# A change to a kernel

A Trainium2 kernel in raw Bass. Each change is traced through the code before it is run; then its result is given, and at the end why.

## The inputs

From the reference program:

~~~python
kernel_name = 'mk_prb_d4_jaxref_r8_e63c30'
~~~

The reference program's inputs, by name, type and shape:

~~~text
L0_attn_x: float32 [4, 1024, 128]
L0_attn_W: float32 [128, 128]
L0_attn_bias: float32 [128]
L0_ffn_W_r: float32 [128, 128]
L0_ffn_W_k: float32 [128, 128]
L0_ffn_W_v: float32 [128, 128]
L0_ffn_mu_r: float32 [128]
L0_ffn_mu_k: float32 [128]
L1_attn_qkv: float32 [128, 3, 16, 64]
L1_attn_out_w: float32 [16, 64, 128]
L1_attn_rpe_bias: float32 [16, 256]
L1_ffn_gate_w: float32 [128, 8]
L1_ffn_gate_b: float32 [8]
L1_ffn_w1: float32 [8, 128, 512]
L1_ffn_b1: float32 [8, 512]
L1_ffn_w2: float32 [8, 512, 128]
L1_ffn_b2: float32 [8, 128]
L1_ffn_ln_g: float32 [128]
L1_ffn_ln_b: float32 [128]
L2_attn_Wq: float32 [128, 128]
L2_attn_Wk: float32 [128, 128]
L2_attn_Wv: float32 [128, 128]
L2_attn_Wo: float32 [128, 128]
L2_ffn_router_w: float32 [128, 8]
L2_ffn_router_b: float32 [8]
L2_ffn_w1: float32 [8, 128, 512]
L2_ffn_b1: float32 [8, 512]
L2_ffn_w2: float32 [8, 512, 128]
L2_ffn_b2: float32 [8, 128]
L2_ffn_ow1: float32 [128, 512]
L2_ffn_ob1: float32 [512]
L2_ffn_ow2: float32 [512, 128]
L2_ffn_ob2: float32 [128]
L3_attn_conv_w: float32 [128, 1, 3]
L3_attn_maa_x: float32 [128]
L3_attn_maa_w: float32 [128]
L3_attn_maa_k: float32 [128]
L3_attn_maa_v: float32 [128]
L3_attn_maa_r: float32 [128]
L3_attn_maa_g: float32 [128]
L3_attn_maa_w1: float32 [128, 160]
L3_attn_maa_w2: float32 [5, 32, 128]
L3_attn_time_decay: float32 [128]
L3_attn_decay_w1: float32 [128, 64]
L3_attn_decay_w2: float32 [64, 128]
L3_attn_Wr: float32 [128, 128]
L3_attn_Wk: float32 [128, 128]
L3_attn_Wv: float32 [128, 128]
L3_attn_Wg: float32 [128, 128]
L3_attn_Wo: float32 [128, 128]
L3_attn_ln_w: float32 [128]
L3_attn_ln_b: float32 [128]
L3_attn_gate_w: float32 [128, 128]
L3_attn_gate_b: float32 [128]
L3_ffn_W_r: float32 [128, 128]
L3_ffn_W_k: float32 [128, 128]
L3_ffn_W_v: float32 [128, 128]
L3_ffn_mu_r: float32 [128]
L3_ffn_mu_k: float32 [128]
~~~

## The kernel

This version passes the check below. Parts that the changes do not touch are left out, as marked.

~~~python
import concourse.bass as bass
from concourse import mybir
from contextlib import ExitStack
import numpy as np
F32 = mybir.dt.float32
BF16 = mybir.dt.bfloat16
U32 = mybir.dt.uint32
I32 = mybir.dt.int32
ALU = mybir.AluOpType
ACT = mybir.ActivationFunctionType
AX = mybir.AxisListType
P = 128
B, T = 4, 1024
N = B * T
NT = N // P
TT = T // P
CH = 512
CT = CH // P
# ... lines 19 to 23 left out
    def sb(self, name, shape, dt=F32):
        return self.ctx.enter_context(self.nc.sbuf_tensor(f"{self.tag}_{name}", shape, dt))
    def ps(self, name, shape=(P, CH), dt=F32):
        return self.ctx.enter_context(self.nc.psum_tensor(f"{self.tag}_{name}", list(shape), dt))
    def sem(self, name):
        s = self.nc.alloc_semaphore(f"{self.tag}_{name}")
        self.sems.append(s)
        return s
# ... lines 32 to 35 left out
def load_columns(sp, sem, dst, src, lo=0, hi=None):
    hi = hi or src.shape[1]
    cuts = list(range(lo, hi, 2048)) + [hi]
# ... lines 39 to 42 left out
    ph = Phase(nc, "init")
    loaded, made = ph.sem("loaded"), ph.sem("made")
    small_in, blank, scanned, filled, cut = (ph.sem(n) for n in ("smallin", "blank", "scanned", "filled", "cut"))
    K = P - 1
    H, S = 16, 256
# ... lines 48 to 106 left out
def layernorm(nc, G, tag, loads=None):
    ph = Phase(nc, tag)
    X, XNT = G["X"], G["XNT"]
    stats = ph.sb("stats", [P, NT, 6])
    mean, half, sq, m2, var, sd, rstd = (ph.sb(n, [P, NT]) for n in ("mean", "half", "sq", "m2", "var", "sd", "rstd"))
    XR = G["XR"]
# ... lines 113 to 146 left out
            def scaled(h):
                dve.wait_ge(rstd_done, h + 1)
                for c in range(h * H // CT, (h + 1) * H // CT):
                    for n in range(c * CT, (c + 1) * CT):
                        ins = scale(dve, n)
                    ins.then_inc(xn_dve, 1)
# ... lines 153 to 185 left out
def channel_mix(nc, G, tag, wr, wk, wv, mu_r, mu_k, attn=None):
    ph = Phase(nc, tag)
    X, XNT = G["X"], G["XNT"]
    NC = NT // CT
    NV = 1 if attn else 2
    dx, xr, xk, sig, kr, k2, prod, delta = (ph.sb(n, [P, 2, CH]) for n in ("dx", "xr", "xk", "sig", "kr", "k2", "prod", "delta"))
# ... lines 192 to 200 left out
        ph.sem(n) for n in names)
    def tokens(c, by):
        return XNT[:, c // 2, by + c % 2 * CH:by + (c % 2 + 1) * CH]
# ... lines 204 to 206 left out
            def mix(c):
                s = c % 2
                dve.tensor_tensor(dx[:, s, :], tokens(c, 1), tokens(c, 0), ALU.subtract).then_inc(dx_done, 1)
                if c >= 2:
                    dve.wait_ge(rk_done, c - 1)
                dve.wait_ge(dx_done, c + 1)
                dve.scalar_tensor_tensor(xr[:, s, :], dx[:, s, :], mu_r, tokens(c, 0), ALU.mult, ALU.add)
                dve.scalar_tensor_tensor(xk[:, s, :], dx[:, s, :], mu_k, tokens(c, 0), ALU.mult, ALU.add).then_inc(mixed, 1)
# ... lines 215 to 260 left out
            def first(c):
                s = c % 2
                pe.wait_ge(mixed, c + 1)
                if c >= 2:
                    pe.wait_ge(relu_done, c - 1)
                    pe.wait_ge(sig_done, c - 1)
                pe.matmul(psk[s][:, :], wk, xk[:, s, :], start=True, stop=True)
                pe.matmul(psr[s][:, :], wr, xr[:, s, :], start=True, stop=True).then_inc(rk_done, 1)
                if attn:
                    if c >= 2:
                        pe.wait_ge(delta_done, c - 1)
                    pe.matmul(psa[s][:, :], wc[:, :], tokens(c, 1), start=True, stop=True)
            def second(c):
                s = c % 2
                pe.wait_ge(k2_done, c + 1)
                if c >= NV:
                    pe.wait_ge(delta_done, c - NV + 1)
                pe.matmul(psv[c % NV][:, :], wv, k2[:, s, :], start=True, stop=True).then_inc(v_done, 1)
            def turn(c):
                s = c % 2
                pe.wait_ge(delta_done, c + 1)
                if c >= NV:
                    pe.wait_ge(x_done, c - NV + 1)
                for k in range(CT):
                    ins = pe.transpose(pst[c % NV][:, k * P:(k + 1) * P], delta[:, s, k * P:(k + 1) * P], G["ident"][:, :])
                ins.then_inc(tr_done, 1)
# ... lines 287 to 300 left out
def attention(nc, G, tag, wq_all, wk_all, wv_all, wo_all, tab, scale, w1, w2, trips, sp_extra, pool_extra, join=None):
    ph = Phase(nc, tag)
    X, XNT = G["X"], G["XNT"]
    XR = G["XR"][:, :, :].rearrange("p n d -> p (n d)")
# ... lines 305 to 309 left out
    IT = NG * B
# ... lines 311 to 331 left out
    pair = ph.ps("B", (P, HG, CH))
# ... lines 333 to 336 left out
    pP = ph.ps("P")
# ... lines 338 to 341 left out
    t_ps, t_sb_a, t_sb_d, pv_ps, o_sb, y_ps, x_sb = (
        ph.sem(n) for n in ("tps", "tsba", "tsbd", "pvps", "osb", "yps", "xsb"))
# ... lines 344 to 356 left out
        lo, hi = keys(step % E, c)
# ... lines 358 to 373 left out
    with nc.Block() as block:
# ... lines 375 to 389 left out
        def _(pool):
# ... lines 391 to 405 left out
            for it in range(IT):
                g, b = divmod(it, B)
                this, after = (slice((g0 + n) * P, (g0 + n + 1) * P) for n in (g, g + 1))
# ... lines 409 to 430 left out
        def _(pe):
# ... lines 432 to 458 left out
            def output(bank, p, j):
                for t, i in enumerate(TILES[j]):
                    ins = pe.matmul(bank[:, t * P:(t + 1) * P], mU[p % 2][:, i * P:(i + 1) * P], wo[:, :], start=True, stop=True)
                ins.then_inc(y_ps, 1)
# ... lines 463 to 513 left out
            def turn(step, r):
                pe.wait_ge(n_sb, step * 4 + (2, 4, 4)[r])
                if r == 0 and step + 1 < ALL:
                    pe.wait_ge(s_sb, (step + 1) * R + 2 * HG)
                elif r == 0:
                    pe.wait_ge(t_sb_a, (step - 1) * BY_ACT + 1)
                    pe.wait_ge(t_sb_d, (step - 1) * BY_DVE + 1)
                elif r == 2 and step + 2 >= ALL:
                    pe.wait_ge(s_sb, ALL * R)
                    pe.wait_ge(t_sb_d, step * BY_DVE)
                blocks = [(r, k) for k in range(TT)] if r < 2 else [(0, TT), (1, TT)]
                for j, (u, k) in enumerate(blocks):
                    for h in range(2):
                        rows = slice(h * QH, (h + 1) * QH)
                        ins = pe.transpose(pT[r][h][:, j * QH:(j + 1) * QH], units[step % 3][u][rows, k * P:(k + 1) * P],
                                           G["ident"][rows, rows])
                ins.then_inc(t_ps, 1)
# ... lines 531 to 679 left out
        def _(dve):
# ... lines 681 to 685 left out
            def bias(step, c, u):
# ... lines 687 to 692 left out
                L = (tile_of(e, c) + 1) * P
                lo, hi = keys(e, c)
                first, end = L - 1 - lo, L - hi - 1
# ... lines 696 to 764 left out
def alibi_attention(nc, G, V9, qstack, kstack, w1, w2, ybuf, R):
    ph = Phase(nc, "a2")
    HU = V9.shape[2]
    IT = V9.shape[1]
# ... lines 769 to 772 left out
    NS = 3
    mix = G["XR"][:, :, :].rearrange("p a b -> p (a b)").rearrange("p (i t c) -> p i t c", i=IT, t=TT)
# ... lines 775 to 809 left out
    e_ps, e_sb, weighed, o_sb, r_inv = (ph.sem(n) for n in ("eps", "esb", "weighed", "osb", "rinvs"))
    combined = ph.sem("combined")
    def ahead(it, n, turn):
        if turn and n in (OUT1, OUT0):
            return None
        half, first_n, without = (0, 0, OUT1) if n < MAXIMA else (1, MAXIMA, OUT0)
# ... lines 816 to 820 left out
        for i, lo, hi in banks[k]:
# ... lines 822 to 855 left out
    with nc.Block() as block:
        @block.gpsimd
        def _(pool):
# ... lines 859 to 870 left out
            for it in range(IT):
# ... lines 872 to 881 left out
                for t in range(it * NT // IT, (it + 1) * NT // IT):
                    place = bass.IndirectOffsetOnAxis(ap=R["place"][:, t:t + 1], axis=0)
# ... lines 884 to 918 left out
        def _(pe):
            def first(it, at_pair):
# ... lines 921 to 950 left out
            def second(it, q):
# ... lines 952 to 1089 left out
def alibi_out(nc, G, wo, R):
    ph = Phase(nc, "a2o")
    X = G["X"]
    mix = G["XR"][:, :, :].rearrange("p a b -> p (a b)").rearrange("p (i t c) -> p i t c", i=4 * B, t=TT)
    rows = ph.sb("rows", [P, 2, CT, 4, 32])
# ... lines 1095 to 1097 left out
    r_sb, t_ps, t_sb, y_ps, y_sb = (ph.sem(n) for n in ("rsb", "tps", "tsb", "yps", "ysb"))
    chunks = NT // CT
    with nc.Block() as block:
        @block.tensor
        def _(pe):
            def turn(c):
                if c >= 2:
                    pe.wait_ge(t_sb, c - 1)
                pe.wait_ge(r_sb, c + 1)
                for j in range(CT):
                    ins = pe.transpose(pT[c % 2][:, j * P:(j + 1) * P],
                                       rows[:, c % 2, j, :, :].rearrange("p g d -> p (g d)"), G["ident"][:, :])
                ins.then_inc(t_ps, 1)
# ... lines 1111 to 1145 left out
def moe_route(nc, G, gw, gb, R):
    ph = Phase(nc, "f1r")
    XNT, XR = G["XNT"], G["XR"]
# ... lines 1149 to 1160 left out
    count, first = ph.sb("count", [P, E]), ph.sb("first", [P, E])
# ... lines 1162 to 1167 left out
        ph.sem(n) for n in ("const", "own", "biassb", "biasps", "lgps", "bothsb", "cntps", "difsb", "exsb"))
    ends_sb, ends_ps, past_sb, eid_ps, rows_out = (
        ph.sem(n) for n in ("endssb", "endsps", "pastsb", "eidps", "rowsout"))
# ... lines 1171 to 1220 left out
            dve.tensor_scalar(dg[:, :], G["ident"][0:E, 0:E], gb, None, ALU.mult).then_inc(bias_sb, 1)
# ... lines 1222 to 1274 left out
def moe_tiles(nc, G, w12, b2, R):
    ph = Phase(nc, "f1t")
# ... lines 1277 to 1293 left out
        ph.sem(n) for n in ("wok", "bok", "xps", "xsb", "up", "gelu", "down", "sumsb", "ysb", "spreadps", "spreadsb"))
    with nc.Block() as block:
# ... lines 1296 to 1321 left out
        def _(pe):
            def turn(t):
                if t % 8 == 0:
                    pe.wait_ge(rows_in[t // 8], 16)
                if t >= 2:
                    pe.wait_ge(x_sb, t - 1)
                pe.transpose(pX[t % 2][:, :], xs[:, t, 0:P], G["ident"][:, :]).then_inc(x_ps, 1)
# ... lines 1329 to 1396 left out
def routing(nc, G, layer):
    W, TL = P + 1, 2 * NT + 8
    def sb(name, shape, dt):
        return layer.enter_context(nc.sbuf_tensor("f1" + name, shape, dt))
# ... lines 1401 to 1403 left out
    R["rows"] = nc.dram_tensor("f1_rows", [N, P], F32).ap()
# ... lines 1405 to 1425 left out
def collect(G, R, wts, join):
    def fetch(sp):
        G["in2_n"] = load_columns(sp, G["in2"], G["WB"], wts[1])
        join["load"](sp)
    def gather(pool, k):
        c, t = divmod(k, NT)
        place = bass.IndirectOffsetOnAxis(ap=R["slot"][:, c, t:t + 1], axis=0)
        if c == 0:
            pool.indirect_dma_start(out=R["acc"][:, t, :], out_offset=None, in_=R["outs"][:, :], in_offset=place)\
                .then_inc(R["gathered"], 16)
        else:
            if t == 0:
                pool.wait_ge(R["gathered"], 16 * NT)
            pool.indirect_dma_start(out=R["acc"][:, t, :], out_offset=None, in_=R["outs"][:, :], in_offset=place,
                                    compute_op=ALU.add).then_inc(R["joined"], 16)
    return fetch, gather
def moe_join(nc, G, rows, R, free):
    X, acc = G["X"], R["acc"]
    used = [0]
    def carve(n):
        lo, used[0] = used[0], used[0] + n
# ... lines 1447 to 1450 left out
    mean, half, sq, m2, var, sd, rstd, shift = (carve(NT) for _ in range(8))
# ... lines 1452 to 1517 left out
def front(nc, G, rw, rb, w1, b1, w2, b2, ow1, ob1, ow2, rows, buf, ybuf, wq, wk, wv, V9, qstack, kstack, scale, R):
    ph = Phase(nc, "f2")
    X, XNT, XR = G["X"], G["XNT"], G["XR"]
# ... lines 1521 to 1526 left out
        lo, used[0] = used[0], used[0] + n
# ... lines 1528 to 1542 left out
        ph.sb(n, [P, NT]) for n in ("eid", "rank", "valid", "inval", "spare", "slot", "scf", "gaf", "tmp"))
# ... lines 1544 to 1552 left out
        ph.sem(n) for n in ("biassb", "biasps", "lgps", "own", "onehot", "cntps", "slots"))
    o_up, o_relu, o_down, o_sum, o_add = (ph.sem(n) for n in ("oup", "orelu", "odown", "osum", "oadd"))
    v_ps, v_sb, j_ps, j_high, j_rest, j_mid, j_low = (
        ph.sem(n) for n in ("vps", "vsb", "jps", "jhigh", "jrest", "jmid", "jlow"))
    parts_out = [ph.sem(f"partsout{n}") for n in range(NP)]
    bt_ps, bt_sb, up, act_up, dve_up, down, act_down, yt_ps, yt_sb = (
        ph.sem(n) for n in ("btps", "btsb", "up", "actup", "dveup", "down", "actdown", "ytps", "ytsb"))
# ... lines 1560 to 1568 left out
    with nc.Block() as block:
        @block.sync
        def _(sp):
# ... lines 1572 to 1576 left out
            for j in range(1, JOBS, 2):
                b, s, _, place = job(j)
# ... lines 1579 to 1610 left out
        def _(pe):
# ... lines 1612 to 1702 left out
            def turn(n):
                group = groups[n]
                pe.wait_ge(act_down, ready(group))
                if n < 2:
                    pe.wait_ge(bt_sb, len(groups))
                else:
                    pe.wait_ge(yt_sb, n - 1)
                for t in group:
                    ins = pe.transpose(pS[n % 2][:, (t - group[0]) * P:(t - group[0] + 1) * P], yT[:, t * P:(t + 1) * P],
                                       G["ident"][:, :])
                ins.then_inc(yt_ps, 1)
# ... lines 1714 to 1725 left out
        def _(act):
# ... lines 1727 to 1738 left out
            def high(j):
                b, s, half, place = job(j)
# ... lines 1741 to 1743 left out
                act.activation(parts[:, place, 0, half * CH:(half + 1) * CH], pS[j % 2][:, :], ACT.Copy,
                               scale=(scale, 1.0)[s]).then_inc(j_high, 1)
            def output(e):
                act.wait_ge(down, e + 1)
                act.activation(yT[:, e * CAP:(e + 1) * CAP], pY[e % 2][:, 0:CAP], ACT.Identity,
                               bias=b2[:, e:e + 1]).then_inc(act_down, 1)
# ... lines 1750 to 1770 left out
        def _(dve):
# ... lines 1772 to 1789 left out
            def split(j):
                b, s, half, place = job(j)
# ... lines 1792 to 1802 left out
            dve.tensor_scalar(dg[:, :], G["ident"][0:E, 0:E], rb, None, ALU.mult).then_inc(bias_sb, 1)
# ... lines 1804 to 1871 left out
def wkv(nc, G, tag, w, mixer, spare, out):
    ph = Phase(nc, tag)
    X, XNT = G["X"], G["XNT"]
    HK = 8
    GN_EPS = 1e-5 * 64
    NS = B * HK
# ... lines 1878 to 1882 left out
    r, k, dec, g, gate, xv, dx = (tile(n, True) for n in ("r", "k", "dec", "g", "gate", "xv", "dx"))
    ca, cc, x5, t5a, xw, xk, xr, xg = (tile(n) for n in ("ca", "cc", "x5", "t5a", "xw", "xk", "xr", "xg"))
    yg, yc, sq, rs = (tile(n) for n in ("yg", "yc", "sq", "rs"))
# ... lines 1886 to 1889 left out
    t5b, td = ph.sb("t5b", [64, CH]), ph.sb("td", [P, CH])
    warm = ph.sb("warm", [P, 1])
    eps, centre, less = ph.sb("geps", [P, 1]), ph.sb("centre", [P, P]), ph.sb("less", [P, 1])
    pV = kv = [ph.ps(f"V{i}", (P, T)) for i in range(2)]
    pY = ph.ps("Y", (P, T))
# ... lines 1895 to 1918 stand in the diff
    NEXT = {0: ((("t5a", 0),), (("t5a", 1),), (("t5b", 0),)),
            1: ((("m_w", 0), ("m_v", 0)),),
            2: ((("m_w", 1), ("m_v", 1)),),
            3: ((("d1", 0),), (("d2", 0), ("d2", 1))),
            4: ((("m_k", 0), ("m_r", 0)),),
            5: ((("gate", 0),), (("gate", 1),), (("k", 0),), (("m_k", 1), ("m_r", 1))),
# ... lines 1925 to 1939 stand in the diff
            ring += [key for group in products(b, v) for key in group]
    ring += [(kind, B - 1, h) for kind in ("cen", "var", "out") for h in range(2)]
    place = {key: n for n, key in enumerate(ring)}
# ... lines 1943 to 1948 stand in the diff
    def shifted(b, h, by):
        return XNT[:, b, by + h * CH:by + (h + 1) * CH]
    with nc.Block() as block:
        @block.sync
        def _(sp):
            def store(c, n):
                sp.dma_start(rows_out[:, c * CT:(c + n) * CT, :], X[:, c * CT:(c + n) * CT, :]).then_inc(stored, 16)
            sp.wait_ge(l_x, 2)
            sp.wait_ge(emptied["out"], 2)
# ... lines 1958 to 1964 left out
        def _(pool):
            def conv(b, h):
                cut, n = cuts[h], 2 * b + h + 1
                pool.wait_ge(ca_sb, n)
                pool.tensor_tensor(dx[b % 2][:, cut], dx[b % 2][:, cut], ca[:, cut], ALU.add).then_inc(dx1, 1)
                pool.wait_ge(dx1, n)
                pool.tensor_tensor(dx[b % 2][:, cut], dx[b % 2][:, cut], cc[:, cut], ALU.add).then_inc(dx2, 1)
            def begin(b):
                for h in range(2):
                    cut, n = cuts[h], 2 * b + h + 1
                    pool.wait_ge(xm_sb, n - 2)
                    pool.tensor_tensor(x5[:, cut], x5[:, cut], shifted(b, h, 1), ALU.add).then_inc(x5_sb, 1)
            def add_x(b):
                for h in range(2):
                    cut, n = cuts[h], 2 * b + h + 1
# ... lines 1980 to 1995 stand in the diff
            for b in range(B):
                for v in range(HK):
                    n, s, q = b * HK + v, v % 2, v % NR
                    if v == 0:
                        pool.wait_ge(emptied["r"], 2 * b + 2)
                    if n >= NR:
                        pool.wait_ge(y_ps, (n - NR) // 2 + 1)
                    pool.wait_ge(scanned, n + 1)
# ... lines 2004 to 2017 left out
        def _(pe):
# ... lines 2019 to 2023 left out
            def product(kind, b, h):
# ... lines 2025 to 2034 left out
                elif kind == "gate":
                    pe.wait_ge(dx2, count)
                    ins = pe.matmul(out[:, :], w["gate_w"], dx[b % 2][:, cut], start=True, stop=True)
                elif kind == "d1":
                    pe.wait_ge(emptied["m_w"], 2 * b + 2)
                    for half in range(2):
                        pe.matmul(out[64 * half:64 * half + 64, :], w["decay_w1"], shifted(b, half, 1), start=True, stop=False)
                    for half in range(2):
                        ins = pe.matmul(out[64 * half:64 * half + 64, :], w["decay_w1"], xw[:, cuts[half]], start=False,
                                        stop=True)
                elif kind in ("k", "r", "g"):
# ... lines 2046 to 2051 stand in the diff
                elif kind == "var":
# ... lines 2053 to 2059 stand in the diff
                ins.then_inc(c_ps, 1)
            def side_by_side(group):
                for key in group:
                    free(*key)
                for kind, b, h in group:
                    out, cut = bank(kind, b, h), cuts[h]
                    if kind == "d2":
                        pe.wait_ge(emptied["d1"], b + 1)
                        rows = slice(64 * h, 64 * h + 64)
                        pe.matmul(out[:, :], w["decay_w2"][rows, :], td[rows, :], start=True, stop=True).then_inc(c_ps, 1)
# ... lines 2070 to 2095 left out
            def add(n):
                b, v = divmod(n, HK)
                pe.wait_ge(sr_sb, n + 2)
                if v == 0:
                    if b:
                        pe.wait_ge(yg_sb, b)
                    else:
                        pe.wait_ge(l_x, 3)
# ... lines 2104 to 2106 left out
                        ins = pe.matmul(pY[cols:cols + 32, cut], w["pick"][:, 32 * sub:32 * sub + 32], Sr[u % NR][:, cut],
                                        start=(sub == 0), stop=(sub == 1), skip_group_check=True)
                ins.then_inc(y_ps, 1)
            def early(v):
                step(of(0, START[v]))
# ... lines 2112 to 2131 stand in the diff
            early(0)
            first(0)
            first(1)
            early(1)
            second(0)
            first(2)
            early(2)
            second(1)
            turn(0)
# ... lines 2141 to 2151 stand in the diff
                for v in range(HK):
# ... lines 2153 to 2192 stand in the diff
                    act.activation(dx[b % 2][:, cut], shifted(b, h, 1), ACT.Identity, scale=less[:, 0:1]).then_inc(ca_sb, 1)
            def begin(b):
                scale_x(b, 0)
                scale_x(b, 1)
            def weigh_dx(b):
                for h in range(2):
                    act.wait_ge(dx2, 2 * b + h + 1)
                    act.activation(x5[:, cuts[h]], dx[b % 2][:, cuts[h]], ACT.Identity, scale=w["maa_x"]).then_inc(xm_sb, 1)
            def evacuate(kind, b, halves=(0, 1)):
                for h in halves[:1] if kind in ("t5b", "d1") else halves:
# ... lines 2203 to 2208 left out
                    elif kind == "gate":
                        if b >= 2:
                            act.wait_ge(yg_sb, b - 1)
# ... lines 2212 to 2214 left out
                    elif kind == "d2":
                        ins = act.activation(dec[s][:, cut], src[:, :], ACT.Exp, bias=w["time_decay"])
                    elif kind == "k":
                        ins = act.copy(k[s][:, cut], src[:, :])
                    elif kind == "r":
# ... lines 2220 to 2226 stand in the diff
                    else:
                        ins = act.activation(rs[:, cut], src[:, :], ACT.Ln, bias=eps[:, 0:1])
                    ins.then_inc(emptied[kind], 1)
            def squares(b):
                for h in range(2):
                    act.wait_ge(emptied["cen"], 2 * b + h + 1)
                    act.activation(sq[:, cuts[h]], yc[:, cuts[h]], ACT.Square).then_inc(sq_sb, 1)
            def decay(b):
                act.wait_ge(emptied["d2"], 2 * b + 2)
# ... lines 2236 to 2271 stand in the diff
                if b + 1 < B:
                    evacuate("t5a", b + 1)
                    evacuate("t5b", b + 1)
                if b == 0:
                    evacuate("gate", 0)
                if b + 2 < B:
                    begin(b + 2)
# ... lines 2279 to 2295 stand in the diff
                    evacuate("gate", b + 1)
                    evacuate("k", b + 1, (0,))
                if b:
                    shape(b - 1)
                if b + 1 < B:
                    evacuate("k", b + 1, (1,))
                if b == 0:
                    weigh_dx(2)
# ... lines 2304 to 2326 stand in the diff
                                             ALU.add).then_inc(dx2, 1)
                    dve.wait_ge(dx2, n)
                    dve.scalar_tensor_tensor(x5[:, cut], dx[0][:, cut], w["maa_x"], shifted(b, h, 1), ALU.mult,
                                             ALU.add).then_inc(x5_sb, 1)
            def mix(name, b, h):
                kind, cut = "m_" + name, cuts[h]
                dst = xv[b % 2] if name == "v" else mixed[name]
                dve.wait_ge(c_ps, place[kind, b, h] + 1)
                dve.scalar_tensor_tensor(dst[:, cut], bank(kind, b, h)[:, :], w["maa_" + name], dx[b % 2][:, cut], ALU.add,
                                         ALU.mult).then_inc(emptied[kind], 1)
            def add_x(b, h):
                dst, cut = xv[b % 2], cuts[h]
                dve.wait_ge(emptied["m_v"], 2 * b + h + 1)
                dve.tensor_tensor(dst[:, cut], dst[:, cut], shifted(b, h, 1), ALU.add).then_inc(xv_sb, 1)
            def gated(b):
# ... lines 2342 to 2355 stand in the diff
                    lo = b * TT + h * CT
                    dve.tensor_tensor(X[:, lo:lo + CT, :], X[:, lo:lo + CT, :],
                                      bank("out", b, h)[:, :].rearrange("p (k d) -> p k d", k=CT),
                                      ALU.add).then_inc(emptied["out"], 1)
            dve.tensor_tensor(centre[:, :], G["ident"][:, :], w["mean8"], ALU.subtract).then_inc(consts, 1)
# ... lines 2361 to 2385 stand in the diff
            interpolate(1)
            interpolate(2)
            mix("w", 0, 0)
            mix("v", 0, 0)
            weighed(0)
            mix("w", 0, 1)
# ... lines 2392 to 2408 stand in the diff
                    dve.wait_ge(v_ps, n + 1)
                    if v == 0:
# ... lines 2411 to 2424 stand in the diff
                            mix("v", b + 1, v - 1)
                        if v in (4, 5):
                            mix("k", b + 1, v - 4)
                            mix("r", b + 1, v - 4)
                        if v == 6:
                            mix("g", b + 1, 0)
# ... lines 2431 to 2456 stand in the diff
    cols, at = [[], [], []], {}
    def put(name, m, part=0):
        m = np.asarray(m)
        if m.shape[0] < P:
            m = np.concatenate([m, np.zeros((P - m.shape[0], m.shape[1]), m.dtype)], 0)
# ... lines 2462 to 2514 left out
    rows = np.stack([a["L1_ffn_ln_g"], a["L1_ffn_ln_b"], a["L2_ffn_ob2"]])
    return [np.ascontiguousarray(np.concatenate(c, 1)) for c in cols] + [np.ascontiguousarray(rows)], at
def build(nc, x, wts, rows, out, at, stages="0f1g23h"):
    with ExitStack() as ctx:
        def sb(name, shape, dt=F32):
            return ctx.enter_context(nc.sbuf_tensor(name, shape, dt))
        G = dict(X=sb("X", [P, NT, P]), XNT=sb("XNT", [P, B, TP]), XR=sb("XR", [P, NT, P]),
                 WA=sb("WA", [P, max(wts[0].shape[1], wts[2].shape[1])]), ident=sb("ident", [P, P]),
                 tri=sb("tri", [P, P]), ones=sb("ones", [P, P]), eps=sb("eps", [P, 1]), x_dram=x)
# ... lines 2524 to 2526 left out
        def w(name, rows=P):
# ... lines 2528 to 2530 left out
        qstack = nc.dram_tensor("qstack", [B * 16, 54, T], BF16).ap()
        kstack = nc.dram_tensor("kstack", [B * 16, 54, T], BF16).ap()
# ... lines 2533 to 2543 left out
        low, high = w("w12")[:, 0:4 * T], w("w12")[:, 4 * T:8 * T]
        with ExitStack() as layer:
# ... lines 2546 to 2549 left out
            R["acc"] = layer.enter_context(nc.sbuf_tensor("f1acc", [P, NT, P], F32))
# ... lines 2551 to 2553 left out
        if "2" in stages:
            buf = nc.dram_tensor("slots", [8 * 160 + N, P], F32).ap()
            ybuf = nc.dram_tensor("slot_out", [8 * 160 + 1, P], F32).ap()
            with nc.sbuf_tensor("V9", [P, 4 * B, 4, TT, 9], F32) as V9, nc.sbuf_tensor("f2place", [P, NT], U32) as place:
# ... lines 2558 to 2587 left out
~~~

## The check

Each version is built for the chip and then run in the instruction-level simulator with its race detector on. The run must end, and the outputs must be finite and agree with the reference within bounds. A version can fail by a data race, a semaphore race, a deadlock, NaN or inf, wrong values, a read of memory that it has not written, or a refusal by the build. The simulator fills memory that was never written with NaN and refuses most reads of bytes that still belong to an earlier tile. The race detector takes semaphore waits and drains, with what follows from them, as order. Queue order serves between TensorE's matmuls and transposes, except in the row-tile case below; on another engine it does not order a compute instruction's write after an earlier compute instruction's read, whatever the distance. It also counts as data races, when nothing orders them, two engines on one PSUM bank and 32-partition quadrant, reads included; two matmuls from different row tiles of one tiling mode into one bank and quadrant; and two Pool instructions in which different Q7 cores both read or both write the same 16 partitions, the cores being counted from each operand's start partition. A wait on an engine's compute instruction covers its earlier compute instructions. Most reads of SBUF or PSUM bytes last written under another tensor's name are refused, padding included.

## Change 1, to the kernel above

~~~diff
--- before.py
+++ after.py
@@ -1895,24 +1895,29 @@
     pC = [ph.ps(f"C{i}") for i in range(2)]
     mw_r, mw_k, mw_v, mu_r, mu_k = mixer
     EARLY = 3
-    SLOT = tuple(c % 3 for c in range(2 * B))
-    LAST_IN = (None, None, None) + tuple(range(2 * B - 3))
+    MID = (3, 4, 5)
+    SLOT = {0: 0, 1: 1, 2: 2, 6: 0, 7: 1}
+    TURN = {c: n for n, c in enumerate(SLOT)}
     mdx, mxr, mxk = (ph.sb(n, [P, 3, CH]) for n in ("mdx", "mxr", "mxk"))
     mkr = [Sf[0][:, 0:CH], Sf[0][:, CH:T], Sf[1][:, 0:CH]]
     mdelta = [Sr[0][:, 0:CH], Sr[0][:, CH:T], Sr[1][:, 0:CH]]
     msig = [Sf[1][:, CH:T], Sr[1][:, CH:T], Sr[2][:, 0:CH]]
     low = [t[:, 0:CH] for t in (*pV, pY)]
     high = [t[:, CH:T] for t in (*pV, pY)]
+    sides = (slice(0, CH), slice(CH, T))
+    wk1, wk0, wr1, wr0 = (ph.sb(n, [P, P]) for n in ("wk1", "wk0", "wr1", "wr0"))
+    l_w, l_wd = ph.sem("lw"), ph.sem("lwd")
     l_dx, l_mixed, l_rk, l_relu, l_k2, l_sig, l_v, l_delta, l_tr, l_x = (
         ph.sem(n) for n in ("ldx", "lmixed", "lrk", "lrelu", "lk2", "lsig", "lv", "ldelta", "ltr", "lx"))
     stored = ph.sem("stored")
     rows_out = out.rearrange("(n p) d -> p n d", p=P)
     consts, ca_sb, x5_sb, dec_sb, xv_sb, rs_sb, g1_sb, g2_sb, gn_sb, yg_sb = (
         ph.sem(n) for n in ("consts", "casb", "x5sb", "decsb", "xvsb", "rssb", "g1sb", "g2sb", "gnsb", "ygsb"))
-    dx1, dx2, xm_sb, sq_sb = (ph.sem(n) for n in ("dx1", "dx2", "xmsb", "sqsb"))
+    dx1, dx2, xm_sb, sq_sb, last_sb, m_k2, l_pk = (ph.sem(n) for n in ("dx1", "dx2", "xmsb", "sqsb", "lastsb", "mk2", "lpk"))
     v_ps, kv_ps, scanned, sum_sb, sr_sb, y_ps, c_ps = (
         ph.sem(n) for n in ("vps", "kvps", "scanned", "sumsb", "srsb", "yps", "cps"))
-    KINDS = ("t5a", "t5b", "gate", "m_w", "m_k", "d1", "m_v", "d2", "m_r", "k", "m_g", "r", "g", "cen", "var", "out")
+    KINDS = ("t5a", "t5b", "gate", "m_w", "m_k", "d1", "m_v", "d2", "m_r", "k", "m_g", "r", "g", "cen", "var", "out",
+             "c_k", "c_r", "c_v", "c_t")
     emptied = {kind: ph.sem("e" + kind.replace("_", "")) for kind in KINDS}
     cuts = (slice(0, CH), slice(CH, T))
     mixed = dict(w=xw, k=xk, r=xr, g=xg)
@@ -1925,15 +1930,20 @@
             6: ((("k", 1),), (("m_g", 0), ("m_g", 1))),
             7: ((("r", 0),), (("r", 1),), (("g", 0),), (("g", 1),))}
     LAST = {2: ((("cen", 0),), (("cen", 1),)), 3: ((("var", 0),), (("var", 1),)), 7: ((("out", 0),), (("out", 1),))}
-    STILL = {0: ((("r", 0),), (("r", 1),)), 2: ((("gate", 0),), (("gate", 1),)), 3: ((("g", 0),), (("g", 1),))}
-    START = {0: NEXT[0], 1: NEXT[1], 2: NEXT[2], 3: NEXT[3][:1], 4: NEXT[4], 5: NEXT[3][1:], 6: NEXT[5][3:],
-             7: NEXT[5][2:3] + NEXT[6]}
+    STILL = {0: ((("r", 0),), (("r", 1),), (("m_g", 0), ("m_g", 1))), 2: ((("gate", 0),), (("gate", 1),)),
+             3: ((("g", 0),), (("g", 1),))}
+    START = {0: NEXT[0], 1: NEXT[1], 2: NEXT[2], 3: NEXT[4], 4: NEXT[5][3:], 5: NEXT[3][:1], 6: NEXT[5][2:3] + NEXT[3][1:],
+             7: NEXT[6][:1]}
+    MIXING = {0: (("c_k", 3), ("c_r", 3)), 1: (("c_v", 3),), 2: (("c_t", 3),), 3: (("c_k", 4), ("c_r", 4)), 4: (("c_v", 4),),
+              5: (("c_t", 4), ("c_k", 5), ("c_r", 5)), 6: (("c_v", 5),), 7: (("c_t", 5),)}
     def of(b, groups):
         return [tuple((kind, b, h) for kind, h in group) for group in groups]
     def products(b, v):
-        after = of(b + 1, NEXT[v]) if b + 1 < B else []
         front = of(b - 1, LAST.get(v, ())) if b else of(0, STILL.get(v, ()))
-        return after + front if v == 7 else front + after
+        if b + 1 == B:
+            return front + [((kind, c, 0),) for kind, c in MIXING[v]]
+        after = of(b + 1, NEXT[v])
+        return after[:2] + front + after[2:] if v == 7 else front + after
     ring = [key for v in range(HK) for group in of(0, START[v]) for key in group]
     for b in range(B):
         for v in range(HK):
@@ -1943,6 +1953,8 @@
     def bank(kind, b, h):
         return pC[place[kind, b, h] % 2]
     def count_of(kind, b, h):
+        if kind in ("c_k", "c_r", "c_v", "c_t"):
+            return MID.index(b) + 1
         return b + 1 if kind in ("t5b", "d1") else 2 * b + h + 1
     def tokens(c, by):
         return XNT[:, c // 2, by + c % 2 * CH:by + (c % 2 + 1) * CH]
@@ -1980,16 +1992,21 @@
                     pool.wait_ge(emptied["m_v"], n)
                     pool.tensor_tensor(xv[b % 2][:, cut], xv[b % 2][:, cut], shifted(b, h, 1), ALU.add).then_inc(xv_sb, 1)
             def scaled(b):
-                pool.wait_ge(rs_sb, b + 1)
+                pool.wait_ge(rs_sb, 2 * b + 2)
                 pool.wait_ge(emptied["cen"], 2 * b + 2)
                 pool.tensor_tensor(yc[:, :], yc[:, :], rs[:, :], ALU.mult).then_inc(g1_sb, 1)
             def final(b):
                 pool.wait_ge(g2_sb, b + 1)
                 pool.wait_ge(emptied["g"], 2 * b + 2)
-                pool.tensor_tensor(yg[:, :], sq[:, :], g[b % 2][:, :], ALU.mult).then_inc(gn_sb, 1)
+                pool.tensor_tensor(yg[:, :], sq[:, :], g[b % 2][:, :], ALU.mult).then_inc(gn_sb, 2)
             pool.memset(eps[:, :], GN_EPS)
             pool.memset(Sb[:, :, T:T + 1], 0.0).then_inc(consts, 1)
             pool.wait_ge(l_mixed, EARLY)
+            pool.tensor_scalar(wk1[:, :], mw_k, mu_k, None, ALU.mult)
+            pool.tensor_scalar(wr1[:, :], mw_r, mu_r, None, ALU.mult).then_inc(l_wd, 1)
+            pool.wait_ge(l_wd, 1)
+            pool.tensor_tensor(wk0[:, :], mw_k, wk1[:, :], ALU.subtract)
+            pool.tensor_tensor(wr0[:, :], mw_r, wr1[:, :], ALU.subtract).then_inc(l_w, 1)
             conv(1, 0)
             conv(1, 1)
             begin(1)
@@ -2046,6 +2063,21 @@
                     pe.wait_ge(emptied["m_" + kind], count)
                     pe.matmul(out[:, :], w["W" + kind], shifted(b, h, 1), start=True, stop=False)
                     ins = pe.matmul(out[:, :], w["W" + kind], mixed[kind][:, cut], start=False, stop=True)
+                elif kind == "c_k":
+                    pe.wait_ge(l_w, 1)
+                    pe.matmul(out[:, :], wk1[:, :], tokens(b, 1), start=True, stop=False)
+                    ins = pe.matmul(out[:, :], wk0[:, :], tokens(b, 0), start=False, stop=True)
+                elif kind == "c_r":
+                    pe.matmul(out[:, :], wr1[:, :], tokens(b, 1), start=True, stop=False)
+                    ins = pe.matmul(out[:, :], wr0[:, :], tokens(b, 0), start=False, stop=True)
+                elif kind == "c_v":
+                    pe.wait_ge(m_k2, MID.index(b) + 1)
+                    ins = pe.matmul(out[:, :], mw_v, xk[:, sides[MID.index(b) % 2]], start=True, stop=True)
+                elif kind == "c_t":
+                    pe.wait_ge(emptied["c_v"], MID.index(b) + 1)
+                    lo = MID.index(b) % 2 * CH
+                    for t in range(CT):
+                        ins = pe.transpose(out[:, t * P:(t + 1) * P], xw[:, lo + t * P:lo + (t + 1) * P], G["ident"][:, :])
                 elif kind == "cen":
                     pe.wait_ge(yg_sb, b + 1)
                     ins = pe.matmul(out[:, :], centre[:, :], yg[:, cut], start=True, stop=True)
@@ -2053,7 +2085,7 @@
                     pe.wait_ge(sq_sb, count)
                     ins = pe.matmul(out[:, :], w["mean8"], sq[:, cut], start=True, stop=True)
                 else:
-                    pe.wait_ge(gn_sb, b + 1)
+                    pe.wait_ge(gn_sb, 2 * b + h + 1)
                     for t in range(CT):
                         lo = h * CH + t * P
                         ins = pe.matmul(out[:, t * P:(t + 1) * P], yg[:, lo:lo + P], w["Wo"], start=True, stop=True)
@@ -2112,20 +2144,21 @@
             def first(c):
                 s = SLOT[c]
                 pe.wait_ge(l_mixed, c + 1)
-                if LAST_IN[c] is not None:
-                    pe.wait_ge(l_x, LAST_IN[c] + 1)
-                if c >= EARLY:
-                    pe.wait_ge(scanned, NS)
-                if c == EARLY + 2:
-                    pe.wait_ge(yg_sb, B)
-                pe.matmul(low[s], mw_k, mxk[:, s, :], start=True, stop=True)
+                pe.matmul(low[s], mw_k, mxk[:, s, :], start=True, stop=True).then_inc(l_pk, 1)
                 pe.matmul(high[s], mw_r, mxr[:, s, :], start=True, stop=True).then_inc(l_rk, 1)
+            def first_k(c):
+                pe.wait_ge(scanned, NS)
+                pe.matmul(low[SLOT[c]], wk1[:, :], tokens(c, 1), start=True, stop=False)
+                pe.matmul(low[SLOT[c]], wk0[:, :], tokens(c, 0), start=False, stop=True).then_inc(l_pk, 1)
+            def first_r(c):
+                pe.matmul(high[SLOT[c]], wr1[:, :], tokens(c, 1), start=True, stop=False)
+                pe.matmul(high[SLOT[c]], wr0[:, :], tokens(c, 0), start=False, stop=True).then_inc(l_rk, 1)
             def second(c):
-                pe.wait_ge(l_k2, c + 1)
+                pe.wait_ge(l_k2, TURN[c] + 1)
                 pe.matmul(low[SLOT[c]], mw_v, mkr[SLOT[c]], start=True, stop=True).then_inc(l_v, 1)
             def turn(c):
                 s = SLOT[c]
-                pe.wait_ge(l_delta, c + 1)
+                pe.wait_ge(l_delta, TURN[c] + 1)
                 for t in range(CT):
                     ins = pe.transpose(high[s][:, t * P:(t + 1) * P], mdelta[s][:, t * P:(t + 1) * P], G["ident"][:, :])
                 ins.then_inc(l_tr, 1)
@@ -2141,11 +2174,9 @@
             early(3)
             early(4)
             turn(1)
-            second(2)
             early(5)
             early(6)
             early(7)
-            turn(2)
             pe.wait_ge(consts, 3)
             values(0)
             for b in range(B):
@@ -2153,40 +2184,37 @@
                     n = b * HK + v
                     if n + 1 < NS:
                         values(n + 1)
+                    if n == 0:
+                        second(2)
+                    if n == 1:
+                        turn(2)
                     step(products(b, v))
                     if n and v % 2 == 0:
                         add(n - 2)
-            first(3)
-            first(4)
+            first_k(6)
+            first_r(6)
             add(NS - 2)
-            second(3)
+            second(6)
             product("cen", B - 1, 0)
             product("cen", B - 1, 1)
-            second(4)
-            turn(3)
-            first(5)
+            turn(6)
+            first_k(7)
             product("var", B - 1, 0)
             product("var", B - 1, 1)
-            first(6)
-            turn(4)
-            second(5)
-            first(7)
-            second(6)
-            turn(5)
+            first_r(7)
+            second(7)
+            turn(7)
             product("out", B - 1, 0)
             product("out", B - 1, 1)
-            turn(6)
-            second(7)
-            turn(7)
         @block.scalar
         def _(act):
             def scale_x(b, h):
                 cut = cuts[h]
                 if b == 0:
-                    act.activation(ca[:, cut], shifted(b, h, 0), ACT.Identity, scale=w["conv_w"][:, 0:1]).then_inc(ca_sb, 1)
+                    act.activation(rs[:, cut], shifted(b, h, 0), ACT.Identity, scale=w["conv_w"][:, 0:1]).then_inc(ca_sb, 1)
                 else:
-                    act.wait_ge(dx2, 2 * b - 1 + h)
                     if b >= 2:
+                        act.wait_ge(dx2, 2 * b - 1 + h)
                         act.wait_ge(emptied["m_g"], 2 * b - 3 + h)
                     act.activation(ca[:, cut], shifted(b, h, 0), ACT.Identity, scale=w["conv_w"][:, 0:1])
                     act.activation(cc[:, cut], shifted(b, h, 2), ACT.Identity, scale=w["conv_w"][:, 2:3])
@@ -2220,7 +2248,7 @@
                         ins = act.copy(r[s][:, cut], src[:, :])
                     elif kind == "g":
                         if b >= 2:
-                            act.wait_ge(gn_sb, b - 1)
+                            act.wait_ge(gn_sb, 2 * b - 2)
                         ins = act.activation(g[s][:, cut], src[:, :], ACT.Silu)
                     elif kind == "cen":
                         ins = act.copy(yc[:, cut], src[:, :])
@@ -2236,36 +2264,48 @@
                 act.activation(dec[b % 2][:, :], dec[b % 2][:, :], ACT.Exp, scale=-1.0).then_inc(dec_sb, 1)
             def deviation(b):
                 act.wait_ge(emptied["var"], 2 * b + 2)
-                act.activation(rs[:, :], rs[:, :], ACT.Exp, scale=-0.5).then_inc(rs_sb, 1)
+                for cut in cuts:
+                    act.activation(rs[:, cut], rs[:, cut], ACT.Exp, scale=-0.5).then_inc(rs_sb, 1)
             def shape(b):
                 act.wait_ge(g1_sb, b + 1)
                 act.activation(sq[:, :], yc[:, :], ACT.Identity, bias=w["ln_b"], scale=w["ln_w"]).then_inc(g2_sb, 1)
-            def chunk(c):
+            def squared(c):
                 s = SLOT[c]
-                act.wait_ge(l_rk, c + 1)
-                if c == EARLY:
+                act.wait_ge(l_pk, TURN[c] + 1)
+                if c == 6:
                     act.wait_ge(sum_sb, NS)
                     act.wait_ge(y_ps, NS // 2 - 1)
                 act.activation(mkr[s], low[s], ACT.Relu).then_inc(l_relu, 1)
-                act.wait_ge(l_relu, c + 1)
+                act.wait_ge(l_relu, TURN[c] + 1)
                 act.activation(mkr[s], mkr[s], ACT.Square).then_inc(l_k2, 1)
-                if c == EARLY + 2:
-                    act.wait_ge(y_ps, NS // 2)
-                act.activation(msig[s], high[s], ACT.Sigmoid).then_inc(l_sig, 1)
+            def sigmoid(c):
+                act.wait_ge(l_rk, TURN[c] + 1)
+                act.activation(msig[SLOT[c]], high[SLOT[c]], ACT.Sigmoid).then_inc(l_sig, 1)
+            def chunk(c):
+                squared(c)
+                sigmoid(c)
+            def middle(c):
+                m = MID.index(c)
+                act.wait_ge(c_ps, place["c_k", c, 0] + 1)
+                act.activation(xk[:, sides[m % 2]], bank("c_k", c, 0)[:, :], ACT.Relu).then_inc(emptied["c_k"], 1)
+                act.wait_ge(emptied["c_k"], m + 1)
+                act.activation(xk[:, sides[m % 2]], xk[:, sides[m % 2]], ACT.Square).then_inc(m_k2, 1)
+                act.wait_ge(c_ps, place["c_r", c, 0] + 1)
+                act.activation(xr[:, sides[m % 2]], bank("c_r", c, 0)[:, :], ACT.Sigmoid).then_inc(emptied["c_r"], 1)
             act.wait_ge(consts, 3)
             begin(0)
+            begin(1)
             evacuate("t5a", 0)
             evacuate("t5b", 0)
             chunk(0)
-            scale_x(1, 0)
             chunk(1)
-            scale_x(1, 1)
             evacuate("d1", 0)
-            chunk(2)
+            evacuate("k", 0, (0,))
             evacuate("d2", 0)
             decay(0)
+            evacuate("k", 0, (1,))
+            chunk(2)
             weigh_dx(1)
-            evacuate("k", 0)
             for b in range(B):
                 if b == 0:
                     evacuate("r", 0)
@@ -2279,17 +2319,22 @@
                 if b == 0:
                     evacuate("g", 0)
                 else:
+                    if b + 1 == B:
+                        middle(3)
                     evacuate("cen", b - 1)
                     squares(b - 1)
                     act.activation(warm[:, :], eps[:, :], ACT.Ln)
                     evacuate("var", b - 1)
                 if b + 1 < B:
                     evacuate("d1", b + 1)
+                if b + 1 < B:
+                    evacuate("d2", b + 1)
                 if b:
                     deviation(b - 1)
                 if b + 1 < B:
-                    evacuate("d2", b + 1)
                     decay(b + 1)
+                else:
+                    middle(4)
                 if b and b + 2 < B:
                     weigh_dx(b + 2)
                 if b + 1 < B:
@@ -2304,23 +2349,23 @@
                 if b + 1 < B:
                     evacuate("r", b + 1)
                     evacuate("g", b + 1)
-            chunk(3)
-            chunk(4)
+                else:
+                    middle(5)
+            chunk(6)
             evacuate("cen", B - 1)
             squares(B - 1)
-            chunk(5)
+            act.activation(warm[:, :], eps[:, :], ACT.Ln)
+            squared(7)
             evacuate("var", B - 1)
             deviation(B - 1)
-            chunk(6)
-            shape(B - 1)
-            chunk(7)
+            sigmoid(7)
         @block.vector
         def _(dve):
             def begin(b):
                 for h in range(2):
                     cut, n = cuts[h], 2 * b + h + 1
                     dve.wait_ge(ca_sb, n)
-                    dve.scalar_tensor_tensor(dx[0][:, cut], shifted(b, h, 1), less[:, 0:1], ca[:, cut], ALU.mult,
+                    dve.scalar_tensor_tensor(dx[0][:, cut], shifted(b, h, 1), less[:, 0:1], rs[:, cut], ALU.mult,
                                              ALU.add).then_inc(dx1, 1)
                     dve.wait_ge(dx1, n)
                     dve.scalar_tensor_tensor(dx[0][:, cut], shifted(b, h, 2), w["conv_w"][:, 2:3], dx[0][:, cut], ALU.mult,
@@ -2342,14 +2387,16 @@
                 dve.wait_ge(y_ps, (b + 1) * HK // 2)
                 dve.wait_ge(emptied["gate"], 2 * b + 2)
                 dve.tensor_tensor(yg[:, :], pY[:, :], gate[b % 2][:, :], ALU.mult).then_inc(yg_sb, 1)
-            def scaled(b):
-                dve.wait_ge(rs_sb, b + 1)
-                dve.wait_ge(emptied["cen"], 2 * b + 2)
-                dve.tensor_tensor(yc[:, :], yc[:, :], rs[:, :], ALU.mult).then_inc(g1_sb, 1)
-            def final(b):
-                dve.wait_ge(g2_sb, b + 1)
-                dve.wait_ge(emptied["g"], 2 * b + 2)
-                dve.tensor_tensor(yg[:, :], sq[:, :], g[b % 2][:, :], ALU.mult).then_inc(gn_sb, 1)
+            def scaled(h):
+                cut = cuts[h]
+                dve.wait_ge(rs_sb, 2 * B - 1 + h)
+                dve.scalar_tensor_tensor(yc[:, cut], yc[:, cut], w["ln_w"], rs[:, cut], ALU.mult, ALU.mult).then_inc(last_sb, 1)
+            def final(h):
+                cut = cuts[h]
+                dve.wait_ge(last_sb, h + 1)
+                dve.wait_ge(emptied["g"], 2 * B)
+                dve.scalar_tensor_tensor(yg[:, cut], yc[:, cut], w["ln_b"], g[(B - 1) % 2][:, cut], ALU.add,
+                                         ALU.mult).then_inc(gn_sb, 1)
             def output(b):
                 for h in range(2):
                     dve.wait_ge(c_ps, place["out", b, h] + 1)
@@ -2361,25 +2408,32 @@
             dve.tensor_scalar(less[:, :], w["conv_w"][:, 1:2], -1.0, None, ALU.add).then_inc(consts, 1)
             def interpolate(c):
                 s = SLOT[c]
-                if LAST_IN[c] is not None:
-                    dve.wait_ge(l_rk, LAST_IN[c] + 1)
                 dve.tensor_tensor(mdx[:, s, :], tokens(c, 1), tokens(c, 0), ALU.subtract).then_inc(l_dx, 1)
                 dve.wait_ge(l_dx, c + 1)
                 dve.scalar_tensor_tensor(mxr[:, s, :], mdx[:, s, :], mu_r, tokens(c, 0), ALU.mult, ALU.add)
                 dve.scalar_tensor_tensor(mxk[:, s, :], mdx[:, s, :], mu_k, tokens(c, 0), ALU.mult, ALU.add).then_inc(l_mixed, 1)
             def weighed(c):
                 s = SLOT[c]
-                dve.wait_ge(l_v, c + 1)
-                dve.wait_ge(l_sig, c + 1)
-                if LAST_IN[c] is not None:
-                    dve.wait_ge(l_tr, LAST_IN[c] + 1)
+                dve.wait_ge(l_v, TURN[c] + 1)
+                dve.wait_ge(l_sig, TURN[c] + 1)
                 dve.tensor_tensor(mdelta[s], msig[s], low[s], ALU.mult).then_inc(l_delta, 1)
             def collect(c):
                 rows = X[:, c * CT:(c + 1) * CT, :]
-                dve.wait_ge(l_tr, c + 1)
-                if c == EARLY:
-                    dve.wait_ge(emptied["out"], 2 * B - 2)
+                dve.wait_ge(l_tr, TURN[c] + 1)
                 dve.tensor_tensor(rows, rows, high[SLOT[c]].rearrange("p (k d) -> p k d", k=CT), ALU.add).then_inc(l_x, 1)
+            def weighed_mid(c):
+                m = MID.index(c)
+                dve.wait_ge(c_ps, place["c_v", c, 0] + 1)
+                dve.wait_ge(emptied["c_r"], m + 1)
+                dve.tensor_tensor(xw[:, sides[m % 2]], xr[:, sides[m % 2]], bank("c_v", c, 0)[:, :],
+                                  ALU.mult).then_inc(emptied["c_v"], 1)
+            def collect_mid(c):
+                rows = X[:, c * CT:(c + 1) * CT, :]
+                dve.wait_ge(c_ps, place["c_t", c, 0] + 1)
+                dve.tensor_tensor(rows, rows, bank("c_t", c, 0)[:, :].rearrange("p (k d) -> p k d", k=CT),
+                                  ALU.add).then_inc(emptied["c_t"], 1)
+                dve.wait_ge(emptied["c_t"], MID.index(c) + 1)
+                dve.sem_inc(l_x, 1)
             dve.wait_ge(consts, 3)
             begin(0)
             interpolate(0)
@@ -2392,17 +2446,13 @@
             mix("v", 0, 1)
             weighed(1)
             collect(0)
+            mix("k", 0, 0)
+            mix("r", 0, 0)
             add_x(0, 0)
             add_x(0, 1)
-            mix("k", 0, 0)
-            mix("r", 0, 0)
-            collect(1)
-            weighed(2)
             mix("k", 0, 1)
             mix("r", 0, 1)
-            mix("g", 0, 0)
-            mix("g", 0, 1)
-            collect(2)
+            collect(1)
             for b in range(B):
                 for v in range(HK):
                     n, s = b * HK + v, v % 2
@@ -2411,14 +2461,25 @@
                         dve.wait_ge(emptied["k"], 2 * b + 2)
                         dve.wait_ge(dec_sb, b + 1)
                     dve.tensor_tensor(kv[s][:, :], pV[s][:, :], k[b % 2][:, :], ALU.mult).then_inc(kv_ps, 1)
+                    if n == 1:
+                        collect(2)
                     if n >= 2:
                         dve.wait_ge(sum_sb, n - 1)
                     dve.wait_ge(kv_ps, n + 1)
                     dve.tensor_tensor_scan(Sf[s][:, :], dec[b % 2][:, :], kv[s][:, :], 0.0, ALU.mult, ALU.add)
                     dve.tensor_tensor_scan(Sb[:, s, T - 1::-1], kv[s][:, ::-1], dec[b % 2][:, ::-1], 0.0,
                                            ALU.add, ALU.mult).then_inc(scanned, 1)
+                    if n == 0:
+                        weighed(2)
+                        mix("g", 0, 0)
+                        mix("g", 0, 1)
                     if b and v == 1:
                         gated(b - 1)
+                    if b + 1 == B:
+                        if v in (1, 4, 6):
+                            weighed_mid({1: 3, 4: 4, 6: 5}[v])
+                        if v in (2, 5):
+                            collect_mid({2: 3, 5: 4}[v])
                     if b + 1 < B:
                         if v in (1, 2):
                             mix("w", b + 1, v - 1)
@@ -2431,26 +2492,17 @@
                             mix("g", b + 1, 1)
                     if b and v == 7:
                         output(b - 1)
-            interpolate(3)
-            interpolate(4)
+            collect_mid(5)
             gated(B - 1)
-            interpolate(5)
-            weighed(3)
-            interpolate(6)
-            weighed(4)
-            collect(3)
-            interpolate(7)
-            scaled(B - 1)
-            collect(4)
-            weighed(5)
-            final(B - 1)
             weighed(6)
-            collect(5)
-            output(B - 1)
-            dve.wait_ge(emptied["out"], 2 * B)
             collect(6)
+            scaled(0)
+            scaled(1)
+            final(0)
+            final(1)
             weighed(7)
             collect(7)
+            output(B - 1)
     ph.end()
 def pack(inputs):
     a = {k: np.asarray(v) for k, v in inputs.items()}
~~~

### Trace

1. Hunks in order.
   - Tables: `SLOT`/`TURN` now cover chunks 0, 1, 2, 6, 7. `MID` is (3, 4, 5), and `MIXING` puts the middle chunks on the `pC` ring. `wk1, wk0, wr1, wr0` and semaphores `l_w, l_wd, last_sb, m_k2, l_pk` are added.
   - Ring: `STILL`, `START` and `products` are reordered; `count_of` gains the c_ kinds.
   - Pool: `scaled` waits `rs_sb` by halves, `final` increments `gn_sb` by 2, and Pool builds the four scaled weights.
   - PE: adds c_k, c_r, c_v, c_t; `out` waits `gn_sb` by halves; `first`/`second`/`turn` are renumbered; second(2) and turn(2) move into the loop; a new tail.
   - ACT: batch 0 uses `rs` in place of `ca`, a dx2 wait is narrowed, and `middle`, `squared`, `sigmoid` are added with a new order.
   - DVE: `scaled`/`final` by halves; `weighed_mid`/`collect_mid` are added; the waits on `emptied["out"]` in `collect` and the tail go; new tail order.

2. New weights. The old mix is t0 + mu*(t1 - t0). The new product is wk1 on `tokens(c, 1)` plus wk0 on `tokens(c, 0)`, with wk1 = mw_k*mu by input partition and wk0 = mw_k - wk1. The algebra agrees. Pool waits `l_wd` before reading wk1 and wr1, and PE waits `l_w` before c_k, with c_r behind it in order. All operands are SBUF. Closed.

3. `scale_x(1, h)` no longer waits dx2. Can ACT overwrite `ca` while DVE reads batch 0's value? Batch 0 now lies in `rs`, so no. Can Pool's dx1/dx2 increments mix with DVE's? Pool first waits `l_mixed` for EARLY = 3, and interpolate(2) follows DVE's begin(0), whose increments are covered. Closed.

4. Start of the ring: t5a0, t5a1, t5b, m_w0, m_v0, m_w1, m_v1, m_k0, m_r0, m_k1, m_r1, d1 (11), k0 (12), d2 (13, 14), k1 (15), r0, r1, m_g0, m_g1. ACT empties d1, k0, d2, k1, then runs chunk(2), then r. DVE mixes k0, r0, k1, r1 before the loop and g in trip 0. The orders agree.

5. Aliases of `Sf` and `Sr` in the first trips.
   - Trip 0 scans into Sf[0], which holds mkr[0] and mkr[1]. DVE has waited l_v 1 and 2 in weighed(0) and weighed(1).
   - Trip 1 scans into Sf[1], which holds mkr[2]; weighed(2) in trip 0 waited `l_v` 3.
   - Pool's write of Sr[1] waits `scanned` 2. The scan of trip 1 follows collect(2), which waits `l_tr` 3, so turn(2) has read mdelta[2].
   - For progress, PE issues second(2) in trip 0 after values(1), and turn(2) in trip 1 after values(2). The waits inside `values` are left out; `add` has its own `l_x` 3 wait for pY.

   Nothing printed makes a cycle here.

6. Middle chunks, batch 3. The ring reads c_k3, c_r3 | c_v3 | cen0, cen1, c_t3 | var0, var1, c_k4, c_r4 | c_v4 | c_t4, c_k5, c_r5 | c_v5 | out0, out1, c_t5. ACT order is middle(3), cen, squares, var, deviation, middle(4), shape, middle(5). DVE does weighed_mid at v 1, 4, 6 and collect_mid at v 2, 5 and after the loop. Each evacuation follows its product, and no wait looks ahead. Chunk 5 reuses side 0 of xk, xr and xw: the `c_ps` waits cover PE's reads, and emptied c_v covers DVE's read of xr. No deadlock.

7. `X` is read and written in place by `collect`, `collect_mid` and `output`. Chunk 3 comes first: output(1) adds it at b=2, v=7, and collect_mid(3) reads it at b=3, v=2. The ring at b=2, v=7 is r0, r1, out0, out1, g0, g1. g0 and g1 reuse the out banks, so PE must wait for both outs to be emptied before them. c_t3 comes later on PE and DVE waits its `c_ps`. Closed. Chunk 4: collect_mid(4) at v=5 ends with `dve.wait_ge(emptied["c_t"], MID.index(c) + 1)`, so output(2) at v=7 finds it complete. Closed.

8. Chunk 5. At b=3, v=7 `output(b - 1)` runs for batch 2; its h=1 add writes tiles lo = 2*8 + 4 = 20 to 23. The next DVE work is `collect_mid(5)`, whose rows are 5*4 = 20 to 23, the same bytes. Its one wait is `c_ps` for c_t5. What does PE wait for before c_t5? With `bank` as place % 2, c_t5 follows out0 and out1 and reuses out0's bank. The body of `free` is left out; that bank's reuse calls for count_of(out, 2, 0) = 5, not out1's 6. The product itself adds `pe.wait_ge(emptied["c_v"], MID.index(b) + 1)`, and weighed_mid(5) came earlier, at v=6. So `c_ps` can arrive while the h=1 add is still writing. The old code carried `dve.wait_ge(emptied["out"], 2 * B - 2)` in `collect`; that line is removed. This place leans a little on `free`.

9. Final tail, with every DVE line printed: collect(6), scaled, final, weighed(7), collect(7), output(3). output(3), h=0, touches chunk 6. PE's out product waits `gn_sb`, raised by DVE's final after collect(6), and a wait on an engine's compute instruction covers its earlier compute instructions. Closed for chunk 6. output(3), h=1, reads tiles 28 to 31, which are collect(7)'s rows. The wait is `c_ps` for out(3, 1). PE issues it after turn(7) and after `gn_sb` 8, raised by final(1), which precedes collect(7) on DVE. collect(7) raises only `l_x` to 8, and no printed PE or DVE line waits for that. The bank freed for out(3, 1) was var's, emptied by ACT. Between collect(7) and this read stands only the h=0 add, whose completion nothing on DVE waits for.

10. Does DVE queue order serve? The Trainium skill's VectorE page says the DRAIN does not make a same-engine read-after-write safe without a semaphore. It also reports that one intervening op removed the stale read in a measurement, but the check takes order from waits and drains, not distance. The kernel itself waits in such cases, for example `dve.wait_ge(dx1, n)`, and the removed `dve.wait_ge(emptied["out"], 2 * B)` ordered output before collect(6). The suspicion stands.

11. Remaining places. The `gn_sb` counts run 2, 4, 6 from Pool, then 7 and 8 from DVE, and match `2 * b + h + 1`. The DVE increments follow Pool's: PE waits 6 for out(2, 1), and later products lead to `rs_sb`. `rs_sb` 7 and 8 match `2 * B - 1 + h`. The tail makes progress: turn(6), first_k(7), var, first_r(7), second(7), turn(7), out. An increment of 2 on a Pool instruction departs from the skill overview's "by 1" for compute semaphores; whether the builder objects is not shown.

12. Weighing. The tail's chunk 7 read after collect(7) lacks order on every printed line, and chunk 5 before it lacks order under the ring's bank rule. Both are unordered read-after-write pairs on `X`, and chunk 5's is met first. Values may well come out right in simulation, but the race detector should refuse them. The forecast is a data race; a build objection to the increment of 2 is a lesser chance.

Verdict before the run: it fails with a data race (chance of passing: 10 in 100).

### Result

The version failed with a data race.

~~~text
RaceCondition: Single-core race (core 0)
READ(X) without proper synchronization with prior op WRITE(X) which is DVE instruction #4010, but this READ is only synchronized with DVE instructions through #4009.
Prior Instruction I-36096 : DVE TensorTensor wait:S[a3_cps]>=125 out=[dt.float32@X_set+2560:[[4096, 128], [1, 512]]] in=[dt.float32@X_set+2560:[[4096, 128], [1, 512]], dt.float32@a3_C0_set:[[512, 128], [1, 512]]] op=AluOpType.add  update:S[a3_eout]++1
Current Instruction I-36098 : DVE TensorTensor wait:S[a3_cps]>=126 out=[dt.float32@X_set+2560:[[4096, 128], [1, 512]]] in=[dt.float32@X_set+2560:[[4096, 128], [1, 512]], dt.float32@a3_C1_set:[[512, 128], [1, 512]]] op=AluOpType.add  update:S[a3_ect]++1
~~~

## Trying a fix

Step 8 found it: #4010, at `a3_cps` 125, is `output(2)`'s h=1 add. The read at 126 is `collect_mid(5)`; offset 2560 is tile 20, and order reaches only #4009. Step 9 names the same slip at `collect(7)` before `output(B - 1)`; both need completion waits.

~~~diff
--- before.py
+++ after.py
@@ -2493,4 +2493,5 @@
                     if b and v == 7:
                         output(b - 1)
+            dve.wait_ge(emptied["out"], 2 * B - 2)
             collect_mid(5)
             gated(B - 1)
@@ -2503,4 +2504,5 @@
             weighed(7)
             collect(7)
+            dve.wait_ge(l_x, 2 * B)
             output(B - 1)
     ph.end()
~~~

`emptied["out"]` reaches 6 with batch 2's h=1 add, already issued when the wait stands. `l_x` reaches 8 with `collect(7)`: three early chunks, three middle ones, then 6 and 7. Both waits follow their producers on DVE, so neither can deadlock, and no buffer or increment is added. The remaining risk is a second fault that the first hid, in the reused mixing tiles or in left-out lines such as the stores. Chance of passing: 85 in 100.

The patched version passed the check.

The run confirms that the patched version passes the check; it was not run on a chip. The patch cures the fault with completion waits and keeps the middle chunks on the ring. It gives up the DVE's freedom to start each later add before the earlier one completes. The first wait could also stand inside `collect_mid` for chunk 5. The reported race concerned only the first wait. No run tested the first hunk without the second, so the need of the second rests on step 9's reading of the code, not on a run.

## Why change 1 failed

The check takes order from waits and drains, and queue order on DVE does not order a read after an earlier write. The Trainium skill's VectorE page likewise says that the DRAIN does not make such a read safe. Before the change, `dve.wait_ge(emptied["out"], 2 * B - 2)` in `collect` ordered batch 2's adds before chunk 3 and every later chunk. For chunks 6 and 7, the tail's `dve.wait_ge(emptied["out"], 2 * B)` held `collect` behind `output`. Harm on a chip is unclear.

The trace in hindsight. The verdict before the run was right. Step 8 decided it. It leaned on the left-out body of `free`, and the message bears it out: the earlier add reads C0, c_t5 uses C1, and order stops one instruction short. Steps 5 and 7 also rested partly on left-out lines (`values`, `free`).

The second place, step 9's read after `collect(7)`, was not reported; the patched version guards it with `dve.wait_ge(l_x, 2 * B)`, that is 8. Step 11's doubt about the increment of 2 is settled for the check: the patched version keeps it and builds.

To carry over. When a change moves an in-place add on DVE next to another add on the same rows and drops a wait, check that some remaining wait or explicit drain covers the earlier add: for a wait, one on its own increment, or one that follows, directly or through another engine, from an increment of that add or of a later DVE compute instruction. A wait for the PE product that feeds the later add serves only if PE had waited, directly or through another engine, for such an increment, as it does for chunk 6.
